# A change to a kernel

A Trainium2 kernel in raw Bass. Each change is traced through the code before it is run; then its result is given, and at the end why.

## The inputs

From the reference program:

~~~python
kernel_name = 'mk_gnn_preln_d1_gnn_r8_25a263'
_drawn_inputs = setup_inputs
def setup_inputs(seed: int=0):
    np.random.seed(seed)
    _w = jnp.asarray
    def _rec_inputs():
        import jax
        import jax.numpy as jnp
        _gk = jax.random.key(seed)
        x = -0.0001006 + 1 * jax.random.normal(jax.random.fold_in(_gk, 1), (6250, 96), jnp.float32)
        _s = jax.random.randint(jax.random.fold_in(_gk, 2), (100000,), 0, 6250, jnp.int32)
        _d = jax.random.randint(jax.random.fold_in(_gk, 3), (100000,), 0, 6250, jnp.int32)
        _loop = jnp.arange(6250, dtype=jnp.int32)
        src = jnp.concatenate([_s, _d, _loop])
        dst = jnp.concatenate([_d, _s, _loop])
        _o = jnp.argsort(dst, stable=True)
        src = src[_o]
        dst = dst[_o]
        edge_attr_96 = -4.21973e-05 + 0.999841 * jax.random.normal(jax.random.fold_in(_gk, 12), (206250, 96), jnp.float32)
        return (x, src, dst, edge_attr_96)
    x, src, dst, edge_attr_96 = _rec_inputs()
    def _L0_gnn_setup():
        import jax, jax.numpy as jnp
        import numpy as np
        N_NODES = 6250
        N_EDGES = 100000
        EMB = 96
        HID = 2 * EMB
        key = jax.random.key(seed)
        ks = jax.random.split(key, 8)
        h = jax.random.normal(ks[0], (N_NODES, EMB), dtype=jnp.float32)
        edge_attr = jax.random.normal(ks[1], (N_EDGES, EMB), dtype=jnp.float32)
        src = jax.random.randint(ks[2], (N_EDGES,), 0, N_NODES, dtype=jnp.int32)
        dst = jax.random.randint(ks[3], (N_EDGES,), 0, N_NODES, dtype=jnp.int32)
        W1 = jax.random.normal(ks[4], (EMB, HID), dtype=jnp.float32) * (1.0 / np.sqrt(EMB))
        b1 = jnp.zeros((HID,), dtype=jnp.float32)
        W2 = jax.random.normal(ks[5], (HID, EMB), dtype=jnp.float32) * (1.0 / np.sqrt(HID))
        b2 = jnp.zeros((EMB,), dtype=jnp.float32)
        eps = jnp.zeros((1,), dtype=jnp.float32)
        return {'h': h, 'edge_attr': edge_attr, 'src': src, 'dst': dst, 'W1': W1, 'b1': b1, 'W2': W2, 'b2': b2, 'eps': eps}
    _L0_gnn_all = _L0_gnn_setup()
    _L0_gnn_in = {k: v for k, v in _L0_gnn_all.items() if k in ('W1', 'b1', 'W2', 'b2', 'eps')}
    del _L0_gnn_all
    return {'x': x, 'src': src, 'dst': dst, 'edge_attr_96': edge_attr_96, 'L0_gnn_W1': _L0_gnn_in['W1'], 'L0_gnn_b1': _L0_gnn_in['b1'], 'L0_gnn_W2': _L0_gnn_in['W2'], 'L0_gnn_b2': _L0_gnn_in['b2'], 'L0_gnn_eps': _L0_gnn_in['eps']}
def setup_inputs(seed=0):
    import zlib
    import numpy as np
    out = dict(_drawn_inputs(seed))
    spreads = {'L0_gnn_b1': (0.0, 0.8), 'L0_gnn_b2': (0.0, 0.8)}
    factors = {}
    for name, (base, spread) in spreads.items():
        noise = np.random.default_rng([zlib.crc32(name.encode()), seed]).standard_normal(out[name].shape)
        drawn = base * np.exp(spread * noise) if base else spread * noise
        out[name] = jnp.asarray(drawn.astype(out[name].dtype))
    for name, factor in factors.items():
        out[name] = (out[name] * factor).astype(out[name].dtype)
    return out
~~~

## The kernel

This version passes the check below. Parts that the changes do not touch are left out, as marked.

~~~python
from contextlib import ExitStack
import concourse.bass as bass
from concourse import mybir
F32 = mybir.dt.float32
I32 = mybir.dt.int32
F16 = mybir.dt.float16
ALU = mybir.AluOpType
ACT = mybir.ActivationFunctionType
AX_X = mybir.AxisListType.X
P = 128
STEP = 32
TILE_NODES = 2
TPB = P // TILE_NODES
CHUNK = 16
CHUNKS = TPB // CHUNK
OCT = 8
OCTS = TPB // OCT
GROUP = 32
GROUPS = P // GROUP
GT = 10
TURN = 3
OBS = 4
WINS = 3
WINDOW = P // STEP
SPREAD = 64
SCALE = 4096.0
EDGES_AFTER = 2
RELU_AFTER = 4
SLOTS_AFTER = (10, 2, 0, 6, 10, 8, 4, 9)
SLOTS_FIRST = 0
GATHERED = 5
ATTACHED = (12, 20, 26, 32, 40)
TAIL_CUTS = (8, 18, 34)
FETCH_ROWS = 12
SOURCES_AT = (12, 20, 26)
STORE_LAG = 7
KEYS_AFTER = 24
DEVIATION_AT = (15, 24)
SCALAR_H = 46
RES_FIRST = 40
RES_ROWS = 8
def build(nc, x, src, dst, edge, w1, b1, w2, b2, eps, out):
    N, C = x.shape
    E = src.shape[0]
    H = w1.shape[1] // C
    NT = -(-N // P)
    NM = NT - GATHERED
    NLAST = N - (NT - 1) * P
    ZW = NT * TILE_NODES
    UNDER_H = NT - GROUPS * GT
    SAMPLES = -(-E // STEP)
    PAIRS = -(-NT // 2)
    MPAIRS = -(-NM // 2)
    GE = P * GT
    ELAST = E - GE
    GCOLS = PAIRS * 2 * GROUPS
    assert 0 < UNDER_H < GROUPS * GT and RES_FIRST == GROUPS * GT
    SLOT_CUTS = [sum(SLOTS_AFTER[:o]) for o in range(OCTS + 1)]
    assert SLOT_CUTS[OCTS] == NT
    assert ZW % 2 == 0 and NT <= SPREAD and len(ATTACHED) == GATHERED and not any(a % 2 for a in ATTACHED) and ATTACHED[-1] <= NM - 3
    DP = 126
    DW = 1632
    DK = DW // STEP
    DREST = E - DP * DW
    assert 0 < DREST < DW and DW % STEP == 0 and P * DK >= SAMPLES + WINDOW
    LASTROW = SAMPLES
    MAXR = -(-SAMPLES // 4) + 1
    HALF = 24
    FAR = 32767
    OUT_AT = P
    GATHERED_OUT_AT = 2 * P
    TURN_AT = 2 * P
    with ExitStack() as ctx:
        def sb(name, shape, dt=F32):
            return ctx.enter_context(nc.sbuf_tensor(name, shape, dt))
        def pb(name, shape, dt=F32):
            return ctx.enter_context(nc.psum_tensor(name, shape, dt))
        def sem(name):
            return ctx.enter_context(nc.semaphore(name))
        keys_dram = nc.dram_tensor("packed_keys", [P * DK, STEP * 2], I32).ap()
        h_dram = nc.dram_tensor("h_rows", [NT * P, 2 * C], F16).ap()
        x_sb = sb("x_sb", [P, NT, C])
        hl = sb("hl", [P, NT, 2 * C], F16)
        adj_home = sb("adj", [P, 2, NT, P], F16)
        adj = [adj_home[:, k, :, :] for k in range(2)]
        edge_home = sb("edges", [P, TURN, GROUPS, GT, C])
        edges = [edge_home[:, k, :, :, :] for k in range(TURN)]
        dst_sb = [sb(f"dst{k}", [P, GROUPS, GT], I32) for k in range(TURN)]
        gather_home = sb("gathered_edges", [P, 2, GROUPS, GT, C])
        gathered = [gather_home[:, k, :, :, :] for k in range(2)]
        gather_rows = [gathered[k].rearrange("p g t c -> p (g t c)").bitcast(F16).rearrange("p (g t c) -> p g t c", g=GROUPS, t=GT) for k in range(2)]
        assert GATHERED * GROUPS * GT <= 5 * DK
        sources_home = sb("sources", [P, 5 * DK], I32)
        gather_src = sources_home[:, 0:GATHERED * GROUPS * GT].rearrange("p (j g t) -> p j g t", j=GATHERED, g=GROUPS)
        gather_hot = sb("gather_hot", [P, GROUPS * GT, GROUP])
        hot_words = gather_hot[:, :, :].rearrange("p t w -> p (t w)")
        taken = [0]
        def early_words(count):
            taken[0] += count
            assert taken[0] <= GROUPS * GT * GROUP
            return hot_words[:, taken[0] - count:taken[0]]
        gather_hot16 = sb("gather_hot16", [P, GROUPS * GT, GROUP], F16)
        gather_rel16 = sb("gather_rel16", [P, GROUPS, GT, 2], F16)
        z_home = sb("z", [P, CHUNKS, CHUNK, ZW], F16)
        lo_home = sb("lo_hot", [P, CHUNKS, CHUNK, P], F16)
        z = [z_home[:, k, :, :] for k in range(CHUNKS)]
        lo_hot = [lo_home[:, k, :, :] for k in range(CHUNKS)]
        hot = [sb(f"hot{k}", [P, GROUPS * GT, GROUP]) for k in range(2)]
        hot16 = sb("hot16", [P, GROUPS * GT, GROUP], F16)
        rel16 = sb("rel16", [P, GROUPS, GT, 2], F16)
        rel = sb("rel", [P, GROUPS, GT])
# ... lines 112 to 119 left out
        D = scratch[0][:, 0:DW + 1]
        S = scratch[1][:, 0:DW]
# ... lines 122 to 126 left out
        CONSTS_AT = 6 * NT + 2 * GCOLS
# ... lines 128 to 134 left out
        SH = PAIRS + 1
# ... lines 136 to 180 left out
        hid = sb("hid", [C + 1, H, P])
        ob = [sb(f"ob{k}", [P, C]) for k in range(OBS)]
        gather_agg = sb("gather_agg", [P, C])
        gather_aggT = sb("gather_aggT", [C, P])
        gather_hid = sb("gather_hid", [C + 1, H, P])
        gather_ob = sb("gather_ob", [P, C])
        zeros = sb("zeros", [P, P], F16)
        spare = sb("spare", [P, 1])
# ... lines 189 to 253 left out
        out_done = sem("out_done")
        out_ready = sem("out_ready")
        out_stored = [sem(f"out_stored{k}") for k in range(OBS)]
        first_rel = sem("first_rel")
        first_hot = sem("first_hot")
# ... lines 259 to 268 left out
        gather_out_done = sem("gather_out_done")
        gather_out_ready = sem("gather_out_ready")
        gather_stored = sem("gather_stored")
        g_start = sem("g_start")
        g_row = sem("g_row_chain")
# ... lines 274 to 282 left out
        g_z = sem("g_z_ready")
        g_oct_done = sem("g_oct_done")
        g_oct_read = sem("g_oct_read")
        g_slots_done = sem("g_slots_done")
        g_sums = sem("g_sums_ready")
        g_aggT_done = sem("g_aggT_done")
        g_aggT = sem("g_aggT_ready")
        g_hid_done = sem("g_hid_done")
        g_hid = sem("g_hid_ready")
        g_out_done = sem("g_out_done")
        g_out_ready = sem("g_out_ready")
        g_stored = sem("g_out_stored")
        ROWS = [slice(0, HALF), slice(HALF, NT)]
        THIRDS = [slice(0, 16), slice(16, 32), slice(32, NT)]
        RES = [(RES_FIRST, NT)] + [(t, t + RES_ROWS) for t in range(0, RES_FIRST, RES_ROWS)]
        def all_stored(engine):
            for k in range(OBS):
                engine.wait_ge(out_stored[k], 16 * len(range(k, NM, OBS)))
            engine.wait_ge(gather_stored, 16 * GATHERED)
        def edges_after(b):
            return EDGES_AFTER if b else 1
        def attached(b):
            return ATTACHED.index(b) if b in ATTACHED else None
        RUNS = []
        for b in range(NM):
            RUNS.append(b)
            if b in ATTACHED:
                RUNS.append(NM + ATTACHED.index(b))
        def run_of(b):
            return RUNS.index(b)
        def runs_until(b):
            return RUNS.index(b) + 1
        def gathered_buffer(j):
            return (j + 1) % 2
        def edge_rows(b):
            return edges[run_of(b) % TURN]
        block = ctx.enter_context(nc.Block())
        @block.sync
        def _(sp):
            sp.wait_ge(d_clear, 1)
            sp.dma_start(D[0:DP, :], bass.AP(dst.tensor, 0, [[DW, DP], [1, DW + 1]])).then_inc(d_in, 16)
            sp.dma_start(D[DP:DP + 1, 0:DREST], dst[DP * DW:E].rearrange("(o k) -> o k", o=1)).then_inc(d_in, 16)
            sp.wait_ge(s_clear, 1)
            sp.dma_start(S[0:DP, :], src[0:DP * DW].rearrange("(p k) -> p k", k=DW)).then_inc(s_in, 16)
            sp.dma_start(S[DP:DP + 1, 0:DREST], src[DP * DW:E].rearrange("(o k) -> o k", o=1)).then_inc(s_in, 16)
            sp.dma_start(x_sb[:, 0:HALF, :], x[0:HALF * P, :].rearrange("(t p) c -> p t c", p=P)).then_inc(x_in[0], 16)
            sp.dma_start(x_sb[:, HALF:NT - 1, :], x[HALF * P:(NT - 1) * P, :].rearrange("(t p) c -> p t c", p=P)).then_inc(x_in[1], 16)
            sp.wait_ge(x_clear, 1)
            sp.dma_start(x_sb[0:NLAST, NT - 1, :], x[(NT - 1) * P:N, :]).then_inc(x_in[1], 16)
            sp.wait_ge(words_ready, 1)
            sp.wait_ge(lows_ready, 1)
            sp.dma_start(keys_dram.rearrange("(p k) e -> p (k e)", p=P), packed.rearrange("p e two -> p (e two)")).then_inc(keys_stored, 16)
            with nc.allow_non_contiguous_dma(reason="bias of 192 values to columns"):
                sp.dma_start(b1_sb[:, :], b1.rearrange("(j c) -> c j", c=C)).then_inc(w_in, 16)
            sp.dma_start(w1_sb[:, :, :], w1.rearrange("k (j c) -> k j c", c=C)).then_inc(w_in, 16)
            sp.dma_start(w2_sb[0:C, :, :], w2.rearrange("(j k) c -> k j c", k=C)).then_inc(w_in, 16)
            sp.dma_start(w2_sb[C:C + 1, 0, :], b2.rearrange("(o c) -> o c", o=1)).then_inc(w_in, 16)
            sp.dma_start(eps_sb[:, :], eps.partition_broadcast(P)).then_inc(w_in, 16)
            def load(s):
                starts = []
                for g in range(GROUPS):
                    at = RUNS[s] * GROUPS + g
                    starts.append(sp.value_load(e_tab[0:1, at:at + 1], min_val=0, max_val=ELAST))
                    sp.dma_start(dst_sb[s % TURN][:, g, :], dst[bass.ds(starts[g], GE)].rearrange("(p t) -> p t", t=GT)).then_inc(ids_in[s % TURN], 16)
                for g in range(GROUPS):
                    sp.dma_start(edges[s % TURN][:, g, :, :], edge[bass.ds(starts[g], GE), :].rearrange("(p t) c -> p t c", t=GT)).then_inc(edges_in[s % TURN], 16)
            def load_sources(j):
                for g in range(GROUPS):
                    at = (NM + j) * GROUPS + g
                    e0 = sp.value_load(e_tab[0:1, at:at + 1], min_val=0, max_val=ELAST)
                    sp.dma_start(gather_src[:, j, g, :], src[bass.ds(e0, GE)].rearrange("(p t) -> p t", t=GT)).then_inc(gather_src_in[j], 16)
            def store_h(k):
                t0, t1 = ROWS[k].start, ROWS[k].stop
                sp.wait_ge(hl_ready, k + 1)
                sp.dma_start(h_dram[t0 * P:t1 * P, :].rearrange("(t p) c -> p t c", p=P), hl[:, t0:t1, :]).then_inc(h_stored, 16)
            def store(b):
                rows = min(P, N - b * P)
                sp.wait_ge(out_ready, b + 1)
                sp.dma_start(out[b * P:b * P + rows, :], ob[b % OBS][0:rows, :]).then_inc(out_stored[b % OBS], 16)
            def store_gathered(j):
                b = NM + j
                rows = min(P, N - b * P)
                sp.wait_ge(gather_out_ready, j + 1)
                sp.dma_start(out[b * P:b * P + rows, :], gather_ob[0:rows, :]).then_inc(gather_stored, 16)
            sp.wait_ge(tab_ready, 1)
            load(0)
            load(1)
            load(2)
            store_h(0)
            for s in range(TURN, NT):
                sp.wait_ge(edges_done, s - TURN + 1)
                load(s)
                if s == TURN:
                    load_sources(0)
                    store_h(1)
                if s == TURN + 1:
                    load_sources(1)
                if RUNS[s] >= NM:
                    continue
                b = RUNS[s]
                if b in SOURCES_AT:
                    load_sources(SOURCES_AT.index(b) + 2)
                if b >= STORE_LAG:
                    store(b - STORE_LAG)
                if attached(b - STORE_LAG) is not None:
                    store_gathered(attached(b - STORE_LAG))
            for b in range(NM - STORE_LAG, NM + 1):
                if attached(b) is not None and b >= NM - 1:
                    store_gathered(attached(b))
                if b == NM:
                    continue
                store(b)
                if attached(b) is not None and b < NM - 1:
                    store_gathered(attached(b))
            sp.wait_ge(need_ready, 1)
            passes = sp.value_load(need_i[0:1, 3:4], min_val=1, max_val=MAXR)
            all_stored(sp)
            at = sp.alloc_register("edge_row")
            total_passes = sp.alloc_register("sync_passes")
            sp.reg_mov(total_passes, 0)
            value = sp.alloc_register("sync_wait_value")
            def reached(signal, count):
                sp.reg_mov(value, count)
                sp.wait_ge(need_ready, 1)
                sp.wait_ge(signal, value)
            def general_block(b, rows):
                with sp.Fori(0, passes) as r:
                    n = sp.snap(total_passes, min_val=0, max_val=NT * MAXR)
                    reached(g_edges_done, n)
                    for g in range(GROUPS):
                        e0 = sp.value_load(e_gen[0:1, bass.ds(b * GROUPS + g, 1)], min_val=0, max_val=ELAST)
                        sp.reg_mov(at, e0 + r * GE)
                        sp.reg_alu(at, at, ELAST, ALU.min)
                        e1 = sp.snap(at, min_val=0, max_val=ELAST)
                        sp.dma_start(dst_sb[0][:, g, :], dst[bass.ds(e1, GE)].rearrange("(p t) -> p t", t=GT)).then_inc(g_ids_in, 16)
                        sp.dma_start(edges[0][:, g, :, :], edge[bass.ds(e1, GE), :].rearrange("(p t) c -> p t c", t=GT)).then_inc(g_edges_in, 16)
                    sp.reg_add(total_passes, total_passes, 1)
                reached(g_out_ready, b + 1)
                sp.dma_start(out[bass.ds(b * P, rows), :], ob[0][0:rows, :]).then_inc(g_stored, 16)
                reached(g_stored, (b + 1) * 16)
            with sp.If(passes > 1):
                with sp.Fori(0, NT - 1) as b:
                    general_block(b, P)
                general_block(NT - 1, NLAST)
        @block.gpsimd
        def _(pool):
            nc.gpsimd.iota(iota_i[:, :], [[1, P]], base=0, channel_multiplier=0).then_inc(iotas, 1)
            nc.gpsimd.iota(diff_i[:, :], [[1, P]], base=0, channel_multiplier=-1).then_inc(iotas, 1)
            nc.gpsimd.iota(z_marks_i[:, :], [[1, NT], [SPREAD, TILE_NODES]], base=0, channel_multiplier=0).then_inc(iotas, 1)
            nc.gpsimd.iota(base_i[:, :], [[SPREAD * TILE_NODES * P, PAIRS]], base=0, channel_multiplier=SPREAD * TILE_NODES).then_inc(iotas, 1)
            nc.gpsimd.iota(gbase_i[:, :], [[GROUP, GCOLS]], base=0, channel_multiplier=0).then_inc(iotas, 1)
            nc.gpsimd.iota(place_i[:, :], [[1, GT]], base=0, channel_multiplier=GT).then_inc(iotas, 1)
            nc.gpsimd.memset(ones[:, :], 1.0).then_inc(iotas, 1)
            pool.wait_ge(iotas, 7)
            nc.gpsimd.tensor_copy(gbase[:, :], gbase_i[:, :])
            nc.gpsimd.tensor_copy(place[:, :], place_i[:, :])
            nc.gpsimd.tensor_copy(base[:, :], base_i[:, :]).then_inc(bases_ready, 1)
            pool.wait_ge(bases_ready, 1)
            def window(index, to, done):
                nc.gpsimd.indirect_dma_start(out=to[:, :, :].rearrange("p e two -> p (e two)"), out_offset=None, in_=keys_dram,
                                             in_offset=bass.IndirectOffsetOnAxis(ap=index, axis=0)).then_inc(done, 16)
            def fetch(q):
                if q >= WINS:
                    pool.wait_ge(turned, q - WINS + 1)
                window(row_i[:, q:q + 1], win[q % WINS], win_in[q % WINS])
            pool.wait_ge(hist_done, 1)
            pool.wait_ge(words_ready, 1)
            nc.gpsimd.tensor_tensor(steps, D[0:DP + 1, 1:DW + 1], D[0:DP + 1, 0:DW], ALU.subtract).then_inc(steps_ready, 1)
            pool.wait_ge(row_ready, 1)
            pool.wait_ge(keys_stored, 16)
            for q in range(WINS):
                fetch(q)
            pool.wait_ge(w_in, 16 * 5)
            nc.gpsimd.tensor_scalar(eps_sb[:, :], eps_sb[:, :], 1.0, None, ALU.add).then_inc(eps_ready, 1)
            fetch(WINS)
            fetch(WINS + 1)
            pool.wait_ge(h_stored, 32)
            def gather_row(r):
                j, at = r // (GROUPS * GT), r % (GROUPS * GT)
                if j == 0:
                    if at == GROUPS * GT - UNDER_H:
                        pool.wait_ge(res_ready, 1)
                    at = (at + UNDER_H) % (GROUPS * GT)
                g, t = at // GT, at % GT
                k = gathered_buffer(j)
                if r % (GROUPS * GT) == 0:
                    pool.wait_ge(gather_src_in[j], 16 * GROUPS)
                    if j == 1:
                        pool.wait_ge(res_ready, len(RES))
# ... lines 472 to 477 left out
            for r in range(GATHERED * GROUPS * GT):
                if r and r % FETCH_ROWS == 0 and fetched < MPAIRS:
                    fetch(fetched)
                    fetched += 1
# ... lines 482 to 490 left out
            def reached(signal, count):
                pool.reg_mov(value, count)
                pool.wait_ge(need_ready, 1)
                pool.wait_ge(signal, value)
            ROW_OPS = 2
            def general_block(b):
# ... lines 497 to 499 left out
                with pool.Fori(0, passes) as r:
                    n = pool.snap(total_passes, min_val=0, max_val=NT * MAXR)
                    nc.gpsimd.memset(spare[:, :], 0.0).then_inc(g_row, 1)
                    reached(g_row, n * (ROW_OPS + 1) + 1)
                    nc.gpsimd.tensor_scalar(xrow[:, :], xrow[:, :], 4.0, float(LASTROW), ALU.add, ALU.min).then_inc(g_row, 1)
                    reached(g_row, n * (ROW_OPS + 1) + 2)
                    nc.gpsimd.tensor_copy(xrow_i[:, :], xrow[:, :]).then_inc(g_row, 1)
# ... lines 507 to 517 left out
        def _(v):
            link = [0]
            def chain(ins):
                link[0] += 1
                ins.then_inc(link_done, 1)
                v.wait_ge(link_done, link[0])
# ... lines 524 to 539 left out
            def one_hots(out, keys, marks, tiles, width):
                return nc.vector.tensor_tensor(
                    out.rearrange("p t (w two) -> p t w two", two=2),
                    marks[0:out.shape[0], 0:width].rearrange("p (o w two) -> p o w two", o=1, two=2).broadcast_to([out.shape[0], tiles, width // 2, 2]),
                    keys.rearrange("p t (o two) -> p t o two", o=1).broadcast_to([out.shape[0], tiles, width // 2, 2]), ALU.is_equal)
            def moments(t0, t1):
                for t in range(t0, t1):
                    last = nc.vector.bn_stats(bn[:, t, :], x_sb[:, t, :])
                return last
            def variance(k):
                sl = THIRDS[k]
                parts = [bn[:, sl, c:c + 1].rearrange("p t o -> p (t o)") for c in range(6)]
                both, apart, spread = (stat[:, c, sl] for c in range(3))
                nc.vector.tensor_tensor(both, parts[1], parts[4], ALU.add)
                nc.vector.tensor_tensor(spread, parts[2], parts[5], ALU.add)
                chain(nc.vector.tensor_tensor(apart, parts[1], parts[4], ALU.subtract))
                chain(nc.vector.tensor_tensor(apart, apart, apart, ALU.mult))
                chain(nc.vector.scalar_tensor_tensor(spread, apart, C / 4.0, spread, ALU.mult, ALU.add))
                nc.vector.tensor_scalar(spread, spread, 1.0 / C, 1e-5, ALU.mult, ALU.add).then_inc(var_ready, 1)
            def normal(k):
                v.wait_ge(std_ready, k + 1)
                chain(nc.vector.reciprocal(rstd[:, THIRDS[k]], rstd[:, THIRDS[k]]))
                nc.vector.scalar_tensor_tensor(shift[:, THIRDS[k]], stat[:, 0, THIRDS[k]], -0.5, rstd[:, THIRDS[k]],
                                               ALU.mult, ALU.mult).then_inc(norm_ready, 1)
            def rest_of_h():
                v.wait_ge(norm_ready, 3)
                for t in range(SCALAR_H, NT):
                    last = nc.vector.tensor_scalar(h_sb[:, t, :], x_sb[:, t, :], rstd[:, t:t + 1], shift[:, t:t + 1], ALU.mult, ALU.add)
                chain(last)
                nc.vector.tensor_scalar(h_sb[:, SCALAR_H:NT, :], h_sb[:, SCALAR_H:NT, :], 0.0, None, ALU.max).then_inc(h_rest, 1)
            def low_part(k):
                v.wait_ge(h_ready, k + 1)
                if k == 1:
                    v.wait_ge(h_rest, 1)
                v.wait_ge(high_ready, k + 1)
                nc.vector.scalar_tensor_tensor(hl[:, ROWS[k], C:2 * C], h_sb[:, ROWS[k], :], SCALE, hl[:, ROWS[k], 0:C],
                                               ALU.mult, ALU.subtract).then_inc(hl_ready, 1)
# ... lines 577 to 612 left out
            chain(nc.vector.tensor_scalar(e_raw[:, :], oct_ps[:, 0, 0:GCOLS], float(STEP), None, ALU.mult))
            nc.vector.tensor_scalar(e_tab[:, :], e_raw[:, :], float(ELAST), None, ALU.min).then_inc(tab_ready, 1)
            nc.vector.tensor_copy(reach_row[:, :], key_ps[0:1, 2 * P:3 * P]).then_inc(spread_read, 1)
            chain(moments(26, 32))
            variance(1)
            def pick(q):
                v.wait_ge(win_in[q % WINS], (q // WINS + 1) * 16)
                if q >= 2:
                    v.wait_ge(turned, q - 1)
                nc.vector.tensor_scalar(keyT[q % 2][:, :], win[q % WINS][:, :, 0], base[:, q:q + 1], 1.0 / SPREAD, ALU.subtract, ALU.mult).then_inc(keys_ready, 1)
# ... lines 623 to 628 left out
            def passes_needed():
                v.wait_ge(spread_read, 2)
                nc.vector.tensor_scalar(row[:, :], row[:, :], keep[:, 0:1], None, ALU.mult)
                chain(nc.vector.tensor_scalar(e_raw[:, :], e_raw[:, :], keep[:, 0:1], None, ALU.mult))
                nc.vector.tensor_scalar(e_gen[:, :], e_raw[:, :], float(ELAST), None, ALU.min)
                chain(nc.vector.tensor_tensor(span[:, 0:GCOLS - 1], ends[:, 1:GCOLS], span[:, 0:GCOLS - 1], ALU.subtract))
                nc.vector.tensor_reduce(need[:, 1:2], span[:, 0:GCOLS - 1], AX_X, ALU.max)
# ... lines 636 to 644 left out
                chain(nc.vector.tensor_tensor(need[:, 0:1], need[:, 0:1], need[:, 1:2], ALU.max))
                nc.vector.tensor_scalar(need_i[:, 3:4], need[:, 0:1], float(MAXR), None, ALU.min).then_inc(need_ready, 1)
            def residual(piece):
                rows = slice(*RES[piece])
                if piece == 0:
                    v.wait_ge(eps_ready, 1)
                    v.wait_ge(hl_ready, 2)
                nc.vector.scalar_tensor_tensor(x_sb[:, rows, :], h_sb[:, rows, :], eps_sb[:, 0:1], x_sb[:, rows, :],
                                               ALU.mult, ALU.add).then_inc(res_ready, 1)
            def keep_sorted():
                v.wait_ge(falls_done, 1)
                nc.vector.tensor_scalar(keep[:, :], mlp_ps[:, 2 * PAIRS:2 * PAIRS + 1], 0.0, None, ALU.is_equal).then_inc(keep_ready, 1)
            def relative(ids, at, done, value):
                nc.vector.tensor_tensor(rel[:, :, :], ids[:, :, :],
                                        gbase[:, at].rearrange("p (g o) -> p g o", o=1).broadcast_to([P, GROUPS, GT]),
                                        ALU.subtract).then_inc(done, 1)
                v.wait_ge(done, value)
            def compare():
                return nc.vector.tensor_tensor(
                    hot[0][:, :, :],
                    iota_w[:, :].rearrange("p (o w) -> p o w", o=1).broadcast_to([P, GROUPS * GT, GROUP]),
                    rel[:, :, :].rearrange("p g (t o) -> p (g t) o", o=1).broadcast_to([P, GROUPS * GT, GROUP]), ALU.is_equal)
            def first_hots():
                v.wait_ge(ids_in[0], 16 * GROUPS)
                relative(dst_sb[0], slice(0, GROUPS), first_rel, 1)
                compare().then_inc(first_hot, 1)
            def edge_hots(b):
                s = run_of(b)
                v.wait_ge(ids_in[s % TURN], (s // TURN + 1) * (16 * GROUPS))
                if b >= 2:
                    v.wait_ge(hot_ready, b - 1)
                nc.vector.tensor_tensor(rel16[:, :, :, :],
                                        dst_sb[s % TURN][:, :, :].rearrange("p g (t o) -> p g t o", o=1).broadcast_to([P, GROUPS, GT, 2]),
                                        gbase[:, b * GROUPS:(b + 1) * GROUPS].rearrange("p (g o q) -> p g o q", o=1, q=1).broadcast_to([P, GROUPS, GT, 2]),
                                        ALU.subtract).then_inc(rel_ready, 1)
                v.wait_ge(rel_ready, b)
                one_hots(hot16[:, :, :], rel16[:, :, :, :].rearrange("p g t two -> p (g t) two"), iota_z, GROUPS * GT, GROUP).then_inc(narrow_ready, 1)
            def chunk(b, c):
                at = TPB * (b % 2) + CHUNK * c
                if b >= 1:
                    v.wait_ge(oct_done, b * OCTS + (2 * c + 2 - OCTS))
                one_hots(z[c], key2[b // 2 % 2][:, 0, at:at + CHUNK, :], z_marks, CHUNK, ZW)
                one_hots(lo_hot[c], key2[b // 2 % 2][:, 1, at:at + CHUNK, :], iota_z, CHUNK, P).then_inc(z_ready, 1)
            def finish(b):
                v.wait_ge(out_done, b + 1)
                if b < RES_FIRST:
                    v.wait_ge(res_ready, 2 + b // RES_ROWS)
                if b >= OBS:
                    v.wait_ge(out_stored[b % OBS], 16 * (b // OBS))
                nc.vector.tensor_tensor(ob[b % OBS][:, :], x_sb[:, b, :], mlp_ps[:, OUT_AT:OUT_AT + C], ALU.add).then_inc(out_ready, 1)
            def gathered_hots(j):
                s = run_of(NM + j)
                v.wait_ge(ids_in[s % TURN], (s // TURN + 1) * (16 * GROUPS))
                if j >= 1:
                    v.wait_ge(edges_done, runs_until(NM + j - 1))
                nc.vector.tensor_tensor(gather_rel16[:, :, :, :],
                                        dst_sb[s % TURN][:, :, :].rearrange("p g (t o) -> p g t o", o=1).broadcast_to([P, GROUPS, GT, 2]),
                                        gbase[:, (NM + j) * GROUPS:(NM + j + 1) * GROUPS].rearrange("p (g o q) -> p g o q", o=1, q=1).broadcast_to([P, GROUPS, GT, 2]),
                                        ALU.subtract).then_inc(gather_rel, 1)
                v.wait_ge(gather_rel, j + 1)
                one_hots(gather_hot16[:, :, :], gather_rel16[:, :, :, :].rearrange("p g t two -> p (g t) two"), iota_z, GROUPS * GT, GROUP).then_inc(gather_narrow, 1)
            def join_gathered(j):
                v.wait_ge(edges_done, runs_until(NM + j))
                if j >= 1:
                    v.wait_ge(gather_aggT_done, j)
                nc.vector.tensor_reduce(gather_agg[:, :], agg_ps[ATTACHED[j] % 2][:, 2 * C:4 * C].rearrange("p (two c) -> p c two", two=2), AX_X, ALU.add).then_inc(gather_agg_read, 1)
            def join(k):
                return nc.vector.tensor_reduce(agg[:, :], agg_ps[k][:, 0:2 * C].rearrange("p (two c) -> p c two", two=2), AX_X, ALU.add)
            def next_join(n):
                v.wait_ge(agg_done, n + 1)
                if n >= 1:
                    v.wait_ge(aggT_done, n)
                join(n % 2).then_inc(sums_ready, 1)
            def finish_gathered(j):
                v.wait_ge(gather_out_done, j + 1)
                if j >= 1:
                    v.wait_ge(gather_stored, 16 * j)
                nc.vector.tensor_tensor(gather_ob[:, :], x_sb[:, NM + j, :], mlp_ps[:, GATHERED_OUT_AT:GATHERED_OUT_AT + C], ALU.add).then_inc(gather_out_ready, 1)
            for b in range(NM):
                if b == 1:
# ... lines 725 to 728 left out
                chunk(b, 0)
                if attached(b - 1) is not None:
                    join_gathered(attached(b - 1))
                if b == 0:
                    normal(2)
                    rest_of_h()
                    first_hots()
                if b == 2:
                    keep_sorted()
                if b % 2 == 0 and b // 2 + 1 < MPAIRS:
                    pick(b // 2 + 1)
                chunk(b, 1)
                if 1 <= b < NM - 1 and attached(b) is None:
                    edge_hots(b + 1)
                if attached(b) is not None:
                    gathered_hots(attached(b))
                if b >= 4:
                    finish(b - 4)
                if attached(b - 3) is not None:
                    finish_gathered(attached(b - 3))
                if b >= 2:
                    next_join(b - 2)
                if b == 1:
                    low_part(1)
                for c in range(2, CHUNKS):
                    chunk(b, c)
                    if (b == 0 or attached(b) is not None) and c == CHUNKS - 1:
                        edge_hots(b + 1)
                if 2 <= b < 2 + len(RES):
                    residual(b - 2)
            passes_needed()
            finish(NM - 4)
            if attached(NM - 3) is not None:
                finish_gathered(attached(NM - 3))
            next_join(NM - 2)
            finish(NM - 3)
# ... lines 765 to 772 left out
            def reached(signal, count):
                v.reg_mov(value, count)
                v.wait_ge(need_ready, 1)
                v.wait_ge(signal, value)
            REL_OPS = 4
            def general_block(b):
# ... lines 779 to 806 left out
                reached(g_out_done, b + 1)
                nc.vector.tensor_tensor(ob[0][:, :], x_sb[:, bass.ds(b, 1), :].rearrange("p o c -> p (o c)"),
                                        mlp_ps[:, OUT_AT:OUT_AT + C], ALU.add).then_inc(g_out_ready, 1)
            with v.If(passes > 1):
                all_stored(v)
                with v.Fori(0, NT) as b:
                    general_block(b)
        @block.scalar
        def _(act):
            def copy_keys(out, first, tiles):
                return nc.scalar.activation(
                    out[:, :, 0:tiles, :],
                    key_ps[:, 0:2 * P].rearrange("p (a t o) -> p a t o", a=2, o=1)[:, :, first:first + tiles, :].broadcast_to([P, 2, tiles, 2]),
                    ACT.Copy)
            def next_keys(q):
                act.wait_ge(turned, q + 1)
                if q >= 2:
                    act.wait_ge(z_ready, (2 * q - 2) * CHUNKS)
                copy_keys(key2[q % 2], 0, 2 * TPB).then_inc(key_read, 1)
            def read_octet(k, o):
                return nc.scalar.activation(
                    adj[k][:, :, 2 * OCT * o:2 * OCT * (o + 1)].rearrange("p h (t q) -> p t h q", q=2),
                    oct_ps[:, o % 2, :].rearrange("p (t w) -> p t w", w=P)[:, :, 0:ZW].rearrange("p t (h q) -> p t h q", q=2),
                    ACT.Copy, scale=1.0 / SCALE)
            def take_turned(to, at, scale):
                return nc.scalar.activation(to[:, :], key_ps[0:C, at:at + P], ACT.Copy, scale=scale)
            def relu(to, at):
                for j in range(H):
                    last = nc.scalar.activation(to[0:C, j, :], key_ps[0:C, at + P * j:at + P * (j + 1)], ACT.Relu, bias=b1_sb[:, j:j + 1])
                return last
            act.wait_ge(split_ready, 1)
            nc.scalar.activation(packed_lo, S_lo.rearrange("p (e o) -> p e o", o=1).broadcast_to([P, DW, 2]), ACT.Copy).then_inc(lows_ready, 1)
            def deviation(k):
                act.wait_ge(var_ready, k + 1)
                nc.scalar.activation(rstd[:, THIRDS[k]], stat[:, 2, THIRDS[k]], ACT.Sqrt).then_inc(std_ready, 1)
            def high_part(k):
                act.wait_ge(h_ready, k + 1)
                if k == 1:
                    act.wait_ge(h_rest, 1)
                nc.scalar.activation(hl[:, ROWS[k], 0:C], h_sb[:, ROWS[k], :], ACT.Copy, scale=SCALE).then_inc(high_ready, 1)
            deviation(0)
            act.wait_ge(falls_clear, 1)
            act.wait_ge(steps_ready, 1)
            nc.scalar.activation(steps.bitcast(F32), steps, ACT.Relu, scale=-1.0, accum_out=falls[:, 0:1]).then_inc(falls_ready, 1)
            for t in range(SCALAR_H):
                if t in DEVIATION_AT:
                    deviation(DEVIATION_AT.index(t) + 1)
                for k in range(3):
                    if t == THIRDS[k].start:
                        act.wait_ge(norm_ready, k + 1)
                last = nc.scalar.activation(h_sb[:, t, :], x_sb[:, t, :], ACT.Relu, bias=shift[:, t:t + 1], scale=rstd[:, t:t + 1])
                if t + 1 == HALF:
                    last.then_inc(h_ready, 1)
                if t + 1 == KEYS_AFTER:
                    next_keys(0)
                if t + 1 == HALF:
                    high_part(0)
            last.then_inc(h_ready, 1)
            high_part(1)
            act.wait_ge(w_in, 16 * 5)
            def next_turned(n):
                act.wait_ge(aggT_done, n + 1)
                take_turned(aggT, TURN_AT, 1.0).then_inc(aggT_ready, 1)
            def next_relu(n):
                act.wait_ge(hid_done, n + 1)
                if n >= 1:
                    act.wait_ge(out_done, n)
                relu(hid, TURN_AT).then_inc(hid_ready, 1)
            def next_hots(b):
                act.wait_ge(narrow_ready, b)
                if b >= 2:
                    act.wait_ge(edges_done, runs_until(b - 2))
                nc.scalar.activation(hot[b % 2][:, :, :], hot16[:, :, :], ACT.Copy).then_inc(hot_ready, 1)
            def gathered_hots(j):
                act.wait_ge(gather_narrow, j + 1)
                if j >= 1:
                    act.wait_ge(edges_done, runs_until(NM + j - 1))
                nc.scalar.activation(gather_hot[:, :, :], gather_hot16[:, :, :], ACT.Copy, scale=SCALE).then_inc(gather_wide, 1)
            for b in range(NM):
                here, behind = attached(b), attached(b - 1)
                for o in range(OCTS):
                    act.wait_ge(oct_done, b * OCTS + (o + 1))
                    read_octet(b % 2, o).then_inc(oct_read, 1)
                    if o == edges_after(b):
                        if b >= 2:
                            act.wait_ge(aggT_done, b - 1)
                        if b % 2 == 0 and b // 2 + 1 < MPAIRS:
                            next_keys(b // 2 + 1)
                        if behind is not None:
                            act.wait_ge(gather_aggT_done, behind + 1)
                            take_turned(gather_aggT, 0, 1.0 / SCALE).then_inc(gather_aggT_ready, 1)
                        if b >= 2:
                            next_turned(b - 2)
                        if here is not None:
                            gathered_hots(here)
                        if 1 <= b < NM - 1:
                            next_hots(b + 1)
                    if o == RELU_AFTER:
                        if b >= 2:
                            next_relu(b - 2)
                        if behind is not None:
                            act.wait_ge(gather_hid_done, behind + 1)
                            relu(gather_hid, 0).then_inc(gather_hid_ready, 1)
                if b == 0:
                    next_hots(1)
            for n in range(NM - 2, NM):
                next_turned(n)
                next_relu(n)
            act.wait_ge(need_ready, 1)
            passes = act.value_load(need_i[0:1, 3:4], min_val=1, max_val=MAXR)
            total_passes = act.alloc_register("scalar_passes")
            act.reg_mov(total_passes, 0)
            def general_block(b, half):
                with act.Fori(0, passes):
                    n = act.snap(total_passes, min_val=0, max_val=NT * MAXR)
                    act.wait_ge(g_turned, n + 1)
                    act.wait_ge(g_z, n * CHUNKS)
                    copy_keys(key2[0], TPB * half, TPB).then_inc(g_key_read, 1)
                    act.wait_ge(g_slots_done, n)
                    for o in range(OCTS):
                        act.wait_ge(g_oct_done, n * OCTS + (o + 1))
                        read_octet(0, o).then_inc(g_oct_read, 1)
                    act.reg_add(total_passes, total_passes, 1)
                act.wait_ge(g_aggT_done, b + 1)
                take_turned(aggT, TURN_AT, 1.0).then_inc(g_aggT, 1)
                act.wait_ge(g_hid_done, b + 1)
                relu(hid, TURN_AT).then_inc(g_hid, 1)
            with act.If(passes > 1):
                all_stored(act)
                with act.Fori(0, PAIRS - 1) as q:
                    general_block(q * 2, 0)
                    general_block(q * 2 + 1, 1)
                general_block(NT - 1, 0)
        @block.tensor
        def _(pe):
            pe.wait_ge(consts, 1)
            pe.wait_ge(sample_hot, 1)
            for k in range(DK):
                last = nc.tensor.matmul(key_ps[:, 0:PAIRS], slo[:, k, :], shi[:, k, 0:PAIRS], start=(k == 0), stop=(k == DK - 1))
            last.then_inc(hist_done, 1)
            pe.wait_ge(hist_ready, 1)
            nc.tensor.matmul(key_ps[0:PAIRS, P:2 * P], hist[:, :], ones[:, :], start=True, stop=True).then_inc(total_done, 1)
            pe.wait_ge(total_ready, 1)
            for a, tri in ((0, below), (1, upto)):
                nc.tensor.matmul(mlp_ps[:, PAIRS * a:PAIRS * (a + 1)], tri, hist[:, :], start=True, stop=False)
                last = nc.tensor.matmul(mlp_ps[:, PAIRS * a:PAIRS * (a + 1)], total, below[0:PAIRS, 0:PAIRS], start=False, stop=True)
            last.then_inc(cnt_done, 1)
            pe.wait_ge(picked_ready, 1)
            for a in range(2):
                nc.tensor.matmul(oct_ps[:, 0, 512 * a:512 * a + GCOLS], ones[:, :], picked[:, a, :, :].rearrange("p q k -> p (q k)"), start=True, stop=True)
            nc.tensor.transpose(key_ps[0:1, 2 * P:3 * P], reach1[:, :], ident[:, :]).then_inc(spread_done, 1)
            def turn_keys(k, w):
                nc.tensor.matmul(key_ps[:, 0:P], keyT[k][:, :], ident16[:, :], start=True, stop=True)
                return nc.tensor.matmul(key_ps[:, P:2 * P], win_lo[w], ident16[:, :], start=True, stop=True)
            def octet(o):
                for t in range(OCT):
                    at = OCT * (o % 2) + t
                    last = nc.tensor.matmul(oct_ps[:, o % 2, P * t:P * t + ZW], lo_hot[o // 2][:, at, :], z[o // 2][:, at, :], start=True, stop=True)
                return last
            def sum_edges(rows, hots, sums, fresh):
                for t in range(GT):
                    for g in range(GROUPS):
                        last = nc.tensor.matmul(sums[GROUP * g:GROUP * (g + 1), :], hots[:, g * GT + t, :], rows[:, g, t, :],
                                                start=fresh and t == 0, stop=False, skip_group_check=True)
                return last
            def sum_gathered_rows(rows, hots, sums):
                for t in range(GT):
                    for g in range(GROUPS):
                        nc.tensor.matmul(sums[GROUP * g:GROUP * (g + 1), :], hots[:, g * GT + t, :], rows[:, g, t, :],
                                         start=False, stop=False, skip_group_check=True)
            def sum_slots(buf, h0, h1):
                for h in range(h0, h1):
                    last = nc.tensor.matmul(agg_ps[buf][:, 0:2 * C], adj[buf][:, h, :], hl[:, h, :], start=False, stop=(h == NT - 1),
                                            skip_group_check=True)
                return last
            def turn_sums():
                return nc.tensor.transpose(key_ps[0:C, TURN_AT:TURN_AT + P], agg[:, :], ident[:, :])
            def turn_gathered():
                return nc.tensor.transpose(key_ps[0:C, 0:P], gather_agg[:, :], ident[:, :])
            def hidden(turned_sums, at):
                for j in range(H):
                    last = nc.tensor.matmul(key_ps[0:C, at + P * j:at + P * (j + 1)], w1_sb[:, j, :], turned_sums[:, :], start=True, stop=True)
                return last
            def project(hidden_values, at):
                for j in range(H):
                    last = nc.tensor.matmul(mlp_ps[:, at:at + C], hidden_values[0:C + 1 - j, j, :], w2_sb[0:C + 1 - j, j, :], start=(j == 0), stop=(j == H - 1))
                return last
            def next_keys(q):
                pe.wait_ge(keys_ready, q + 1)
                if q >= 1:
                    pe.wait_ge(key_read, q)
                turn_keys(q % 2, q % WINS).then_inc(turned, 1)
# ... lines 999 to 1001 left out
            def next_turn(n):
                pe.wait_ge(sums_ready, n + 1)
                if n >= 1:
                    pe.wait_ge(hid_ready, n)
                turn_sums().then_inc(aggT_done, 1)
            def next_hidden(n):
                pe.wait_ge(aggT_ready, n + 1)
                hidden(aggT, TURN_AT).then_inc(hid_done, 1)
            def output_free(n):
                if n >= 1:
                    pe.wait_ge(out_ready, n)
                else:
                    pe.wait_ge(keep_ready, 1)
            def next_project(n):
                pe.wait_ge(hid_ready, n + 1)
                output_free(n)
                if attached(n) is not None:
                    pe.wait_ge(gather_out_ready, attached(n) + 1)
                project(hid, OUT_AT).then_inc(out_done, 1)
            pe.wait_ge(spread_read, 2)
            for b in range(NM):
                here, behind = attached(b), attached(b - 1)
                for o in range(OCTS):
                    if o % 2 == 0:
# ... lines 1026 to 1029 left out
                    if o == edges_after(b):
                        if b >= 3:
                            pe.wait_ge(hid_ready, b - 2)
                        if attached(b - 2) is not None:
                            pe.wait_ge(gather_hid_ready, attached(b - 2) + 1)
                        if b % 2 == 0 and b // 2 + 1 < MPAIRS:
                            next_keys(b // 2 + 1)
                        if behind is not None:
                            pe.wait_ge(gather_agg_read, behind + 1)
                            turn_gathered().then_inc(gather_aggT_done, 1)
# ... lines 1040 to 1047 left out
                        sum_edges(edge_rows(b), hot[b % 2], agg_ps[b % 2][:, 0:C], True).then_inc(edges_done, 1)
                        if here is not None:
                            k, s = gathered_buffer(here), run_of(NM + here)
                            pe.wait_ge(gather_narrow, here + 1)
# ... lines 1052 to 1055 left out
                            sum_edges(edge_rows(NM + here), gather_hot, agg_ps[b % 2][:, 2 * C:3 * C], False).then_inc(edges_done, 1)
                        if b % 2 == 0 and b // 2 + 1 < MPAIRS:
                            pe.wait_ge(key_read, b // 2 + 2)
                        if behind is not None:
                            pe.wait_ge(aggT_ready, b - 1)
                            pe.wait_ge(gather_aggT_ready, behind + 1)
                            hidden(gather_aggT, 0).then_inc(gather_hid_done, 1)
                        if b >= 2:
                            next_hidden(b - 2)
                        if attached(b - 2) is not None:
                            output_free(b - 3)
                            project(gather_hid, GATHERED_OUT_AT).then_inc(gather_out_done, 1)
                        if b >= 3:
                            next_project(b - 3)
                    if b >= 1 and SLOTS_AFTER[o]:
                        if o == SLOTS_FIRST:
                            pe.wait_ge(oct_read, b * OCTS)
                            if behind is not None:
                                pe.wait_ge(gather_agg_read, behind + 1)
                        if b == 1 and SLOT_CUTS[o] < HALF:
                            pe.wait_ge(hl_ready, 1 if SLOT_CUTS[o + 1] <= HALF else 2)
                        elif b == 1:
# ... lines 1078 to 1130 left out
_INS = ["x", "src", "dst", "edge_attr_96", "L0_gnn_W1", "L0_gnn_b1", "L0_gnn_W2", "L0_gnn_b2", "L0_gnn_eps"]
def kernel(**inputs):
# ... lines 1133 to 1137 left out
    for name in _INS:
        a = np.ascontiguousarray(inputs[name])
        arrays[f"in_{name}"] = a
        args.append(nc.dram_tensor(f"in_{name}", a.shape, mybir.dt.from_np(a.dtype), kind="ExternalInput").ap())
    out = nc.dram_tensor("out", inputs["x"].shape, F32, kind="ExternalOutput").ap()
# ... lines 1143 to 1146 left out
~~~

## The check

Each version is built for the chip and then run in the instruction-level simulator with its race detector on. The run must end, and the outputs must be finite and agree with the reference within bounds. A version can fail by a data race, a semaphore race, a deadlock, NaN or inf, wrong values, a read of memory that it has not written, or a refusal by the build. The simulator fills memory that was never written with NaN and refuses most reads of bytes that still belong to an earlier tile. The race detector takes semaphore waits and drains, with what follows from them, as order. Queue order serves between TensorE's matmuls and transposes, except in the row-tile case below; on another engine it does not order a compute instruction's write after an earlier compute instruction's read, whatever the distance. It also counts as data races, when nothing orders them, two engines on one PSUM bank and 32-partition quadrant, reads included; two matmuls from different row tiles of one tiling mode into one bank and quadrant; and two Pool instructions in which different Q7 cores both read or both write the same 16 partitions, the cores being counted from each operand's start partition. A wait on an engine's compute instruction covers its earlier compute instructions. Most reads of SBUF or PSUM bytes last written under another tensor's name are refused, padding included.

## Change 1, to the kernel above

~~~diff
--- before.py
+++ after.py
@@ -355,15 +355,6 @@
                 t0, t1 = ROWS[k].start, ROWS[k].stop
                 sp.wait_ge(hl_ready, k + 1)
                 sp.dma_start(h_dram[t0 * P:t1 * P, :].rearrange("(t p) c -> p t c", p=P), hl[:, t0:t1, :]).then_inc(h_stored, 16)
-            def store(b):
-                rows = min(P, N - b * P)
-                sp.wait_ge(out_ready, b + 1)
-                sp.dma_start(out[b * P:b * P + rows, :], ob[b % OBS][0:rows, :]).then_inc(out_stored[b % OBS], 16)
-            def store_gathered(j):
-                b = NM + j
-                rows = min(P, N - b * P)
-                sp.wait_ge(gather_out_ready, j + 1)
-                sp.dma_start(out[b * P:b * P + rows, :], gather_ob[0:rows, :]).then_inc(gather_stored, 16)
             sp.wait_ge(tab_ready, 1)
             load(0)
             load(1)
@@ -382,18 +373,6 @@
                 b = RUNS[s]
                 if b in SOURCES_AT:
                     load_sources(SOURCES_AT.index(b) + 2)
-                if b >= STORE_LAG:
-                    store(b - STORE_LAG)
-                if attached(b - STORE_LAG) is not None:
-                    store_gathered(attached(b - STORE_LAG))
-            for b in range(NM - STORE_LAG, NM + 1):
-                if attached(b) is not None and b >= NM - 1:
-                    store_gathered(attached(b))
-                if b == NM:
-                    continue
-                store(b)
-                if attached(b) is not None and b < NM - 1:
-                    store_gathered(attached(b))
             sp.wait_ge(need_ready, 1)
             passes = sp.value_load(need_i[0:1, 3:4], min_val=1, max_val=MAXR)
             all_stored(sp)
@@ -882,6 +861,15 @@
                 if j >= 1:
                     act.wait_ge(edges_done, runs_until(NM + j - 1))
                 nc.scalar.activation(gather_hot[:, :, :], gather_hot16[:, :, :], ACT.Copy, scale=SCALE).then_inc(gather_wide, 1)
+            def store(b):
+                rows = min(P, N - b * P)
+                act.wait_ge(out_ready, b + 1)
+                nc.scalar.dma_start(out[b * P:b * P + rows, :], ob[b % OBS][0:rows, :]).then_inc(out_stored[b % OBS], 16)
+            def store_gathered(j):
+                b = NM + j
+                rows = min(P, N - b * P)
+                act.wait_ge(gather_out_ready, j + 1)
+                nc.scalar.dma_start(out[b * P:b * P + rows, :], gather_ob[0:rows, :]).then_inc(gather_stored, 16)
             for b in range(NM):
                 here, behind = attached(b), attached(b - 1)
                 for o in range(OCTS):
@@ -909,9 +897,17 @@
                             relu(gather_hid, 0).then_inc(gather_hid_ready, 1)
                 if b == 0:
                     next_hots(1)
+                if b >= STORE_LAG:
+                    store(b - STORE_LAG)
+                if attached(b - STORE_LAG) is not None:
+                    store_gathered(attached(b - STORE_LAG))
             for n in range(NM - 2, NM):
                 next_turned(n)
                 next_relu(n)
+            for b in range(NM - STORE_LAG, NM):
+                store(b)
+                if attached(b) is not None:
+                    store_gathered(attached(b))
             act.wait_ge(need_ready, 1)
             passes = act.value_load(need_i[0:1, 3:4], min_val=1, max_val=MAXR)
             total_passes = act.alloc_register("scalar_passes")
~~~

### Trace

1. The diff, hunk by hunk.
 - Hunk 1 (sync): deletes `store(b)` and `store_gathered(j)`, which read `ob[b % OBS]` and `gather_ob`, write `out`, wait on `out_ready` and `gather_out_ready`, and increment `out_stored[k]` and `gather_stored`.
 - Hunk 2 (sync): deletes their calls in the load loop, with lag 7, and the trailing loop over `range(NM - STORE_LAG, NM + 1)`. `all_stored(sp)` stays.
 - Hunk 3 (scalar): defines the same two helpers with `act.wait_ge` and `nc.scalar.dma_start`.
 - Hunk 4 (scalar): calls them at the end of each block `b`, and in a loop over `range(NM - STORE_LAG, NM)` placed after the `next_turned`/`next_relu` tail.

2. Constants. N = 6250 gives NT = 49 and NM = 44. OBS = 4, STORE_LAG = 7 and ATTACHED = (12, 20, 26, 32, 40). The main scalar loop runs b = 0..43 and stores b-7, so it issues stores 0..36. The scalar tail issues 37..43.

3. Is the operand legal on the new engine? The DMA moves SBUF `ob` (fp32) to DRAM `out` (fp32), with no cast and no accumulate. The Trainium skill's DMA page says a DMA issued from ACT is HWDGE, like one from SP. 128 partitions by 96 floats is far below 65,535 descriptors per engine. Nothing here is refused.

4. Are the reads of `ob` ordered after their writes? `store(b)` keeps `act.wait_ge(out_ready, b + 1)`, and `finish(b)` increments `out_ready` on the `tensor_tensor` that writes `ob[b % OBS]`. The write after read is held by `v.wait_ge(out_stored[b % OBS], 16 * (b // OBS))`. At b = 4 it needs 16 on slot 0, which only store(0) can supply, because store(4) waits for finish(4). Each slot therefore has one DMA in flight, and no increment of another store can meet the wait. No race arises, and closure comes from the waits, not from queue order.

5. Does the first trip progress? Vector at b = 7 runs finish(3), with no slot wait. Scalar finishes block 7 and runs store(0), which needs `out_ready` 1, given by finish(0) in vector block 4. Vector at b = 8 runs finish(4) and needs store(0), at the end of scalar block 7. Scalar's block 7 needs octets through 7*8+8 = 64, whose last chunk vector wrote in block 7, and `narrow_ready` 7 and 8 from vector blocks up to 7. PE's block 7 has `next_project(4)`, which waits `out_ready` 4, i.e. finish(3), in vector block 7. Nothing there needs vector block 8, so there is no cycle.

6. A middle trip, b = 30. Vector's finish(26) waits slot 2 for 16*6 = 96, that is stores 2, 6, 10, 14, 18 and 22. Store(22) is issued at the end of scalar block 29, which requires vector work only up to block 29, chunk 3 of 29, `edge_hots(30)` and `next_join(27)` among it. The wait is tighter than before but is met.

7. The gathered stores. `store_gathered(j)` comes at the end of scalar blocks 19, 27, 33 and 39 for j = 0..3. `finish_gathered(j)` runs in vector blocks 15, 23, 29, 35 and 43, and for j >= 1 waits `gather_stored` 16*j. Those counts are supplied by blocks 19 (before 23), 27 (before 29), 33 (before 35) and 39 (before 43). j = 4 is stored in the tail, after store(40), and finish_gathered(4) in block 43 does not need it. No cycle here.

8. The last main trips. Vector block 43 runs finish(39): slot 3, 16*9 = 144, stores 3..35 (nine of them). Store(35) is at the end of scalar block 42. That is met. After the loop vector runs `passes_needed()` (partly left out), then finish(40): slot 0, 16*10 = 160, stores 0, 4, ..., 36. Store(36) is at the end of scalar block 43. That block needs no vector work past the loop, so it is met too.

9. Vector then runs `next_join(NM - 2)` = next_join(42), giving `sums_ready` 43, and then `finish(NM - 3)` = finish(41). Since 41 >= OBS it executes `v.wait_ge(out_stored[1], 16 * 10)`. The main scalar loop issued stores 1, 5, ..., 33 to slot 1: nine stores, 144. The tenth is store(37), the first store in the scalar tail. Can scalar reach it?

10. The scalar tail in its own order:
 - next_turned(42) waits `aggT_done` 43, which follows from `sums_ready` 43. Met.
 - next_relu(42) waits `hid_done` 43 and `out_done` 42. Project(41) needs `output_free(41)`, i.e. `out_ready` 41, given by finish(40). Met.
 - next_turned(43) waits `aggT_done` 44. PE's `next_turn(43)` waits `sums_ready` 44. The printed vector code has next_join only up to 42 before finish(41); the call for 43 is not printed, and the gap that follows finish(41) is left out.
 - next_relu(43) waits `out_done` 43. `next_project(42)` executes `output_free(42)`, which is `pe.wait_ge(out_ready, 42)`. The 42nd increment is finish(41).

11. Does the cycle depend on the unseen placement of next_join(43)? No. Even if next_turned(43) passed, next_relu(43) contains `act.wait_ge(out_done, n)` with n = 43, and project(42) waits `out_ready` 42. Finish(41) increments `out_ready` only after `out_stored[1]` reaches 160. Store(37) stands after next_relu(43) in the scalar stream. The circle is: scalar at next_turned(43) or next_relu(43) → PE project(42) (or turn 43) → vector finish(41) → store(37) → the same scalar stream.

12. Did the former code avoid this? Sync issued store(37) right after its load loop, waiting only for `out_ready` 38, from finish(37) in vector block 41. Sync had no wait on `aggT_done` or `out_done`, so the slot freed independently. The deleted trailing sync loop held exactly that independence, and no remaining sync line increments `out_stored`.

13. Remaining places: `all_stored` on sp, vector and scalar counts 11 stores for each slot k = 0..3, plus 5 gathered stores, and the new calls would total the same. `all_stored(sp)` would only be another waiter in the stuck state.

14. Forecast. Operands, races and slot counts close for blocks 0 to 43. The tail contains a wait cycle fixed by program order, the same on every schedule: finish(41) needs store(37), and store(37) stands behind next_relu(43), which needs finish(41). No earlier fault was found. The run should stop with scalar, PE and vector waiting on each other.

Verdict before the run: it deadlocks (chance of passing: 3 in 100).

### Result

The version deadlocked.

~~~text
DeadlockException: Deadlock detected!
simulate(): machine quiescent with 42 timeline(s) still parked — deadlock:
  core 0 I-10114: parked on SemWait { wait: SyncWait { sync_type: semaphore, id: 164, ant_name: Some("aggT_done"), wait_mode: sem_ge_imm, wait_value: Some(44), wait_reg: None }, receive_overhead_ns: 8 }
  core 0 I-18847: parked on SemWait { wait: SyncWait { sync_type: semaphore, id: 169, ant_name: Some("out_ready"), wait_mode: sem_ge_imm, wait_value: Some(42), wait_reg: None }, receive_overhead_ns: 29 }
~~~

## Trying a fix

Steps 9 to 11 found this circle. The wait `aggT_done` 44 fits scalar's `next_turned(43)`, and `out_ready` 42 fits PE's `output_free(42)`. A repair must issue store(37), store(38) and store(39), which finish(41) to finish(43) await, before that tail.

~~~diff
--- before.py
+++ after.py
@@ -902,8 +902,10 @@
                 if attached(b - STORE_LAG) is not None:
                     store_gathered(attached(b - STORE_LAG))
+            for b in range(NM - STORE_LAG, NM - OBS):
+                store(b)
             for n in range(NM - 2, NM):
                 next_turned(n)
                 next_relu(n)
-            for b in range(NM - STORE_LAG, NM):
+            for b in range(NM - OBS, NM):
                 store(b)
                 if attached(b) is not None:
~~~

Stores 37 to 39 need `out_ready` 38 to 40, from finish(37) to finish(39), the last in vector block 43 before its chunks 2 and 3, whose octets scalar has already read. Slots 1 to 3 then reach 160, freeing finish(41) to finish(43). Stores 40 to 43 and the last gathered store stay behind the tail, where no printed finish awaits them. Totals are unchanged; the left-out vector and PE tails are the remaining risk. Chance of passing: 92 in 100.

The patched version passed the check.

The run confirms that the order closes in the simulator; a chip was not tried. The patch cures the fault, keeps every store on scalar, and puts waits up to `out_ready` 40 ahead of `next_turned(42)`. "A repair must issue store(37), store(38) and store(39)" is too strong: the circle in the message needs only `store(37)` ahead of `next_turned(43)`, where scalar parked; whether `store(38)` must stand there too rests on the left-out tails. `finish(43)` needs `out_done` 44, so `store(39)` could follow the tail.

## Why change 1 failed

The rule comes from the code: a wait on one engine holds back all its later instructions, so no wait ahead of a store may depend on the buffer which that store frees. Before the change the stores stood in sync's stream with the loads, apart from scalar's waits. The Trainium skill's DMA page places DMA waits on the issuing sequencer; by the same circle of waits a chip would likely hang too; not run.

The trace in hindsight. The forecast was right. Steps 9 to 11 decided it, and their counts for slot 1 hold. The message settles where scalar stops: at the first of the two places that step 11 left open. The placement of join 43 and of PE's turn 43 remains unprinted; step 11 did not rest on it. Step 8 rests on `passes_needed()`, which it names as partly left out; PE parked at `out_ready` 42, past its wait for 41, so finish(40) behind that call had run. The patched version ran to its end, which bears out step 14: no earlier fault lay ahead of the circle.

To carry over. When stores that free a ring of buffers move to another engine's queue, count how many are issued before each of that engine's other waits, and check that no wait standing ahead of the next store depends, through other engines, on the buffer it frees.
